# A change to a kernel

A Trainium2 kernel in raw Bass. Each change is traced through the code before it is run; then its result is given, and at the end why.

## The inputs

From the reference program:

~~~python
kernel_name = 'mk_gps_d1_gnn_r8_8fad8c'
~~~

The reference program's inputs, by name, type and shape:

~~~text
x: float32 [6250, 256]
src: int32 [200000]
dst: int32 [200000]
L0_gnn_W0: float32 [256, 256]
L0_gnn_att_src0: float32 [4, 64]
L0_gnn_att_dst0: float32 [4, 64]
L0_gnn_bias0: float32 [256]
L0_gnn_ln_g0: float32 [256]
L0_gnn_ln_b0: float32 [256]
L0_gnn_W1: float32 [256, 256]
L0_gnn_att_src1: float32 [4, 64]
L0_gnn_att_dst1: float32 [4, 64]
L0_gnn_bias1: float32 [256]
L0_gnn_ln_g1: float32 [256]
L0_gnn_ln_b1: float32 [256]
L0_gnn_W2: float32 [256, 256]
L0_gnn_att_src2: float32 [1, 256]
L0_gnn_att_dst2: float32 [1, 256]
L0_gnn_bias2: float32 [256]
L0_gnn_ln_g2: float32 [256]
L0_gnn_ln_b2: float32 [256]
L0_mix_Wqkv: float32 [768, 256]
L0_mix_ln1_g: float32 [256]
L0_mix_ln1_b: float32 [256]
L0_mix_W1: float32 [256, 256]
L0_mix_b1: float32 [256]
L0_mix_W2: float32 [256, 256]
L0_mix_b2: float32 [256]
L0_mix_ln2_g: float32 [256]
L0_mix_ln2_b: float32 [256]
L0_ffn_gamma: float32 [256]
L0_ffn_beta: float32 [256]
L0_ffn_Wr: float32 [256, 8]
L0_ffn_br: float32 [8]
L0_ffn_W1: float32 [8, 256, 512]
L0_ffn_b1: float32 [8, 512]
L0_ffn_W2: float32 [8, 512, 256]
L0_ffn_b2: float32 [8, 256]
~~~

## The kernel

This version passes the check below. Parts that the changes do not touch are left out, as marked.

~~~python
from contextlib import ExitStack
from itertools import zip_longest
import concourse.bass as bass
from concourse import mybir
F32 = mybir.dt.float32
BF16 = mybir.dt.bfloat16
I32 = mybir.dt.int32
ALU = mybir.AluOpType
ACT = mybir.ActivationFunctionType
AX = mybir.AxisListType
P = 128
N = 6250
C = 256
E = 200000
NB = -(-N // P)
TAIL = N - (NB - 1) * P
NPAD = NB * P
H = 4
D = C // H
RW = C + H
GE = 2 * P
TG = -(-E // GE)
WG = 8
# ... lines 24 to 27 left out
TC = -(-(TG + 1) // P)
# ... lines 29 to 31 left out
RING = 4
ROWS_SEEN = "a node block is at most NB - 1, as the walk clamps it"
class Chain:
    def __init__(self, eng, sem, base=0):
        self.eng, self.sem, self.base, self.n = eng, sem, base, 0
    def add(self, ins):
        ins.then_inc(self.sem, 1)
        self.n += 1
    def wait(self):
        self.eng.wait_ge(self.sem, self.base + self.n)
    def link(self, ins):
        self.add(ins)
        self.wait()
# ... lines 45 to 47 left out
class Phase:
# ... lines 49 to 58 left out
    def sb(self, name, shape, dt=F32):
        return self.ctx.enter_context(self.nc.sbuf_tensor(f"{self.name}_{name}", shape, dt))
    def ps(self, name, shape, dt=F32):
        return self.ctx.enter_context(self.nc.psum_tensor(f"{self.name}_{name}", shape, dt))
    def sem(self, name):
        self.sems.append(self.nc.alloc_semaphore(f"{self.name}_{name}"))
        return self.sems[-1]
    def block(self):
        return self.ctx.enter_context(self.nc.Block())
# ... lines 68 to 93 left out
        last = ph.sb("last", [P, GC, 2, P])
# ... lines 95 to 115 left out
        block = ph.block()
        rowT = -(-NG // 2)
        assert rowT <= 512
        flat = dr["dst_pad"].rearrange("t e -> (t e)")
# ... lines 120 to 208 left out
            ch.link(v.tensor_copy(st["words"][:, :], wordS[:, :]))
# ... lines 210 to 253 left out
def broadcast_row(vec):
    return vec.rearrange("(a n) -> a n", a=1).broadcast_to([P, vec.shape[0]])
# ... lines 256 to 262 left out
TILE_RING = 4
def over_ring(eng, step):
    assert NB % TILE_RING == 1
    for slot in range(TILE_RING):
        step(0, slot, False)
    with eng.Fori(1, NB // TILE_RING) as i:
        for slot in range(TILE_RING):
# ... lines 270 to 277 left out
def is_zero(i):
    return isinstance(i, int) and i == 0
def node_phase(nc, layer, st, io, dr):
    first, final = layer == 0, layer == 3
    acc, ADM, own = st["acc"], st["ADM"], st["own"]
    with Phase(nc, f"node{layer}") as ph:
        X = ph.sb("X", [P, TILE_RING, C])
        rows = ph.sb("rows", [P, TILE_RING, RW])
        prev = ph.sb("prev", [P, TILE_RING, C])
        mix = ph.sb("mix", [P, TILE_RING, C])
        O = ph.sb("O", [P, TILE_RING, C])
        Hn = ph.sb("Hn", [P, TILE_RING, C])
        hT = ph.sb("hT", [P, TILE_RING, 2, P])
# ... lines 291 to 298 left out
        WT = ph.sb("WT", [P, 2, C])
# ... lines 300 to 305 left out
        psA = [ph.ps(f"psA{k}", [P, 512]) for k in range(2)]
# ... lines 307 to 313 left out
        w_turned = ph.sem("w_turned")
        wT_ready = ph.sem("wT_ready")
# ... lines 316 to 332 left out
        block = ph.block()
# ... lines 334 to 501 left out
            def step(i, slot, last):
                following = iter(()) if last else gather_in(i + (slot + 1) // TILE_RING, (slot + 1) % TILE_RING, False)
                for _ in zip_longest(following, finish(i, slot, last)):
                    pass
# ... lines 506 to 568 left out
def edge_phase(nc, layer, st, dr):
    acc, ADM, ident, iota = st["acc"], st["ADM"], st["ident"], st["iota"]
    srcT, relT, lastT, words, rises = (st[n] for n in ("srcT", "relT", "lastT", "words", "rises"))
# ... lines 572 to 574 left out
    with Phase(nc, f"edges{layer}") as ph:
# ... lines 576 to 590 left out
        before = ph.sb("before", [P, H, WG])
        after = ph.sb("after", [P, H, WG])
# ... lines 593 to 610 left out
        gathered = [ph.sem(f"gathered{r}") for r in range(RING)]
# ... lines 612 to 632 left out
        summed = ph.sem("summed")
# ... lines 634 to 638 left out
        block = ph.block()
# ... lines 640 to 653 left out
        def exists(i, r, ahead):
            return not isinstance(i, int) or r + ahead < RING
# ... lines 656 to 664 left out
        def _(sp):
            def step(i, r, last):
                w = 4 * i + r
                sp.wait_ge(ran, w + 1)
                sp.dma_start(reset[:, r, :], dr["reset"].rearrange("g h j e -> (g h j) e")[bass.ds(w * S3, S3), :]
                             ).then_inc(reset_in[r], 16)
            over_windows(sp, step)
        @block.gpsimd
        def _(g):
            def step(i, r, last):
                w = 4 * i + r
                g.wait_ge(index_ready, w + 1)
                wait_apart(g, summed, WG * (w + 1), passed_pool)
                for s in range(WS):
                    g.indirect_dma_start(G[r][:, s, :], None, dr["rows"],
                                         bass.IndirectOffsetOnAxis(index[r][:, s:s + 1], 0)).then_inc(gathered[r], 16)
# ... lines 681 to 750 left out
        def _(pe):
# ... lines 752 to 783 left out
            def sums(w, r, groups):
                for g in groups:
# ... lines 786 to 793 left out
                    mm.then_inc(summed, 1)
# ... lines 795 to 803 left out
            def step(i, r, last):
                w = 4 * i + r
# ... lines 806 to 821 stand in the diff
        @block.vector
        def _(v):
            v.sem_inc(ran, RING)
            v.sem_inc(diff_ready, 2)
            v.sem_inc(added, BANKS)
            v.tensor_copy(identb[:, :], ident[:, :]).then_inc(consts, 1)
# ... lines 828 to 830 left out
            def onehots(w, r, c, again=True):
                if again and c == 0:
                    v.wait_ge(ohf_ready, 2 * (w - 2) + 2)
                rel = relT[:, bass.ds(w * WG + 2 * c, 2), :].rearrange("p g j -> p (g j)")
                v.tensor_tensor(OHb[r % 2][:, 4 * c:4 * c + 4, :], iota[:, :].unsqueeze(1).broadcast_to([P, 4, P]),
                                rel.unsqueeze(2).broadcast_to([P, 4, P]), ALU.is_equal).then_inc(oh_ready, 1)
            STEPS = 21
            def step_of(ch, ins):
                ch.add(ins)
                yield
                ch.wait()
            def split(ch, x, to, left, sem):
# ... lines 843 to 845 left out
                v.tensor_tensor(to[2], left, to[1], ALU.subtract).then_inc(sem, 1)
# ... lines 847 to 867 left out
            def maxima(w, r, ch):
# ... lines 869 to 874 left out
                flat = [t[:, :, :].rearrange("p h g -> p (h g)") for t in (here, before, after)]
# ... lines 876 to 908 left out
            def weigh(w, r, c):
                v.wait_ge(weights_ready, w + 1)
                g4 = G[r][:, 4 * c:4 * c + 4, :].rearrange("p s (h f) -> p (s h) f", h=H)
                v.tensor_tensor(g4[:, :, 0:D], g4[:, :, 0:D], g4[:, :, D:D + 1].broadcast_to([P, 4 * H, D]), ALU.mult
                                ).then_inc(weighed, 1)
            def fade_sums(w, b):
# ... lines 915 to 917 left out
                v.tensor_tensor(a, a, fade[:, :].unsqueeze(2).broadcast_to([P, H, D + 1]), ALU.mult).then_inc(faded, 1)
            def add(w, g, b):
                v.wait_ge(summed, WG * w + g + 1 + WG * RING)
# ... lines 921 to 926 left out
            for w in range(2):
                for c in range(4):
                    onehots(w, w, c, False)
            ch = scan(0, 0, 0)
            assert len(list(first_stage(0, 0, ch))) == 21
            def step(i, r, last):
                w = 4 * i + r
                n = (r + 1) % RING
                more = exists(i, r, 2)
# ... lines 936 to 984 stand in the diff
    with Phase(nc, name) as ph:
        stats = ph.sb("stats", [P, NB, 6])
# ... lines 987 to 999 left out
        block = ph.block()
        @block.sync
        def _(sp):
            if gain is not None:
                for n, vec in enumerate((gain, offset)):
                    sp.dma_start(vecs[:, n, :], broadcast_row(vec)).then_inc(vecs_in, 16)
        @block.gpsimd
        def _(g):
            g.memset(eps[:, :], LN_EPS).then_inc(eps_set, 1)
        @block.scalar
        def _(a):
            a.wait_ge(eps_set, 1)
            a.wait_ge(moments, NB)
            a.activation(sd[:, :], mv[:, :, 1], ACT.Sqrt, bias=eps[:, :]).then_inc(sd_ready, 1)
# ... lines 1014 to 1037 left out
def move_tiles(nc, name, to, of):
# ... lines 1039 to 1041 left out
        block = ph.block()
# ... lines 1043 to 1045 left out
        def _(v):
            if len(of.shape) == 2 and of.shape[0] == N:
                v.memset(to[:, NB - 1, :], 0.0).then_inc(cleared, 1)
# ... lines 1049 to 1061 left out
GH = P // M_D
def turn_weights(nc, name, w_dram, out, ident):
    rows = w_dram.shape[0]
    with Phase(nc, name) as ph:
        w = ph.sb("w", [P, rows // P, C])
        ps = [ph.ps(f"ps{k}", [P, 512]) for k in range(2)]
# ... lines 1068 to 1070 left out
        block = ph.block()
        @block.sync
        def _(sp):
            sp.dma_start(w[:, :, :], w_dram.rearrange("(r p) c -> p r c", p=P)).then_inc(w_in, 16)
        @block.tensor
        def _(pe):
            pe.wait_ge(w_in, 16)
            for r in range(rows // P):
                if r >= 2:
                    pe.wait_ge(copied, r - 1)
                for k in range(2):
                    mm = pe.transpose(ps[r % 2][:, k * P:(k + 1) * P], w[:, r, k * P:(k + 1) * P], ident[:, :])
                mm.then_inc(turned, 1)
        @block.vector
        def _(v):
            for r in range(rows // P):
                v.wait_ge(turned, r + 1)
                v.tensor_copy(out[:, :, r * P:(r + 1) * P], ps[r % 2][:, 0:C].rearrange("p (k o) -> p k o", k=2)
                              ).then_inc(copied, 1)
            v.wait_ge(copied, rows // P)
def tile_of(t, b):
    return t[:, bass.ds(b, 1), :].rearrange("p a c -> p (a c)")
def stage_tiles(g, buf, stage, staged, turned):
    def step(i, half, last):
        b = 2 * i + half
        g.wait_ge(turned, b + 1)
        g.tensor_copy(stage[:, half, :], tile_of(buf, b)).then_inc(staged, 1)
    over_tiles(g, step)
def turn_tile(pe, stage, half, ps, ident):
# ... lines 1100 to 1106 stand in the diff
        stage = ph.sb("stage", [P, 2, C])
        xs = ph.sb("xs", [P, 2, C])
        low = ph.sb("low", [P, 2, C])
# ... lines 1110 to 1112 left out
        psA = [ph.ps(f"psA{k}", [P, 512]) for k in range(2)]
        psK = [ph.ps(f"psK{k}", [P, 512]) for k in range(2)]
        psV = [ph.ps(f"psV{k}", [P, 512]) for k in range(2)]
        staged = ph.sem("staged")
        turned = ph.sem("turned")
        xT_ready = ph.sem("xT_ready")
# ... lines 1119 to 1121 left out
        v_ready = ph.sem("v_ready")
        kp_ready = ph.sem("kp_ready")
        outer = ph.sem("outer")
# ... lines 1125 to 1133 stand in the diff
        @block.tensor
        def _(pe):
            for s in (turned, kv_ready, outer):
                pe.sem_inc(s, 2)
            pe.wait_ge(ones_set, 1)
            def keys_values(b, half):
                pe.wait_ge(staged, b + 1)
                pe.wait_ge(xT_ready, b + 1)
                turn_tile(pe, stage, half, psA[half], ident).then_inc(turned, 1)
                pe.wait_ge(xT_ready, b + 3)
# ... lines 1144 to 1208 left out
def mix_queries(nc, st, XN, WT, KV):
    ident = st["ident"]
    with Phase(nc, "queries") as ph:
        stage = ph.sb("stage", [P, 2, C])
        xs = ph.sb("xs", [P, 2, C])
# ... lines 1214 to 1218 left out
        psA = [ph.ps(f"psA{k}", [P, 512]) for k in range(2)]
        psQ = [ph.ps(f"psQ{k}", [P, 512]) for k in range(2)]
        psT = [ph.ps(f"psT{k}", [P, 512]) for k in range(2)]
        staged = ph.sem("staged")
        turned = ph.sem("turned")
        xT_ready = ph.sem("xT_ready")
# ... lines 1225 to 1231 left out
        block = ph.block()
        KW = P + GH
        @block.gpsimd
        def _(g):
            stage_tiles(g, XN, stage, staged, turned)
# ... lines 1237 to 1259 left out
            def step(i, half, last):
                b = 2 * i + half
                if not last:
                    queries(b + 1, 1 - half)
                reads(b, half)
# ... lines 1265 to 1307 left out
            def step(i, half, last):
                b = 2 * i + half
                if not last:
                    feature(b + 1, 1 - half)
                result(b, half)
            over_tiles(v, step)
            v.wait_ge(mixed, NB + 2)
def mix_mlp(nc, st, io, XN, W1T, W2T):
    ident = st["ident"]
    with Phase(nc, "mlp") as ph:
        stage = ph.sb("stage", [P, 2, C])
        xs = ph.sb("xs", [P, 2, C])
        hs = ph.sb("hs", [P, 2, C])
        b1 = ph.sb("b1", [P, 2])
        b2 = ph.sb("b2", [P, C])
        t = ph.sb("t", [P, 2, C])
        psA = [ph.ps(f"psA{k}", [P, 512]) for k in range(2)]
        psH = [ph.ps(f"psH{k}", [P, 512]) for k in range(2)]
        psY = [ph.ps(f"psY{k}", [P, 512]) for k in range(2)]
        biases_in = ph.sem("biases_in")
        staged = ph.sem("staged")
        turned = ph.sem("turned")
        xT_ready = ph.sem("xT_ready")
        hidden = ph.sem("hidden")
        gelu_ready = ph.sem("gelu_ready")
        y_ready = ph.sem("y_ready")
        biased = ph.sem("biased")
        added = ph.sem("added")
        block = ph.block()
        @block.sync
        def _(sp):
            with nc.allow_non_contiguous_dma(reason="256 words, once"):
                sp.dma_start(b1[:, :], io["mix_b1"].rearrange("(k p) -> p k", p=P)).then_inc(biases_in, 16)
            sp.dma_start(b2[:, :], broadcast_row(io["mix_b2"])).then_inc(biases_in, 16)
        @block.gpsimd
        def _(g):
            stage_tiles(g, XN, stage, staged, turned)
        @block.tensor
        def _(pe):
            for s in (turned, hidden, y_ready):
                pe.sem_inc(s, 2)
            def up(b, half):
# ... lines 1350 to 1359 left out
            def down(b, half):
                pe.wait_ge(gelu_ready, b + 3)
                pe.wait_ge(biased, b + 1)
                for k in range(2):
                    mm = pe.matmul(psY[half][:, 0:C], hs[:, half, k * P:(k + 1) * P], W2T[:, k, :],
                                   start=(k == 0), stop=(k == 1))
                mm.then_inc(y_ready, 1)
            up(0, 0)
            def step(i, half, last):
                b = 2 * i + half
                if not last:
                    up(b + 1, 1 - half)
                down(b, half)
            over_tiles(pe, step)
        @block.scalar
        def _(a):
# ... lines 1376 to 1378 left out
            def turn(b, half):
# ... lines 1380 to 1383 left out
            def step(i, half, last):
# ... lines 1385 to 1387 left out
                a.wait_ge(hidden, b + 3)
                a.wait_ge(y_ready, b + 1)
                for g in range(2):
                    ins = a.activation(hs[:, half, g * P:(g + 1) * P], psH[half][:, g * P:(g + 1) * P], ACT.Gelu,
                                       bias=b1[:, g:g + 1])
                ins.then_inc(gelu_ready, 1)
            over_tiles(a, step)
        @block.vector
        def _(v):
            v.sem_inc(biased, 2)
            v.sem_inc(added, 1)
            v.wait_ge(biases_in, 32)
            def step(i, half, last):
                b = 2 * i + half
                v.wait_ge(y_ready, b + 3)
                v.wait_ge(added, b + 1)
                v.tensor_tensor(t[:, half, :], psY[half][:, 0:C], b2[:, :], ALU.add).then_inc(biased, 1)
                v.wait_ge(biased, b + 3)
                v.wait_ge(staged, b + 1)
                v.tensor_tensor(tile_of(XN, b), tile_of(XN, b), t[:, half, :], ALU.add).then_inc(added, 1)
            over_tiles(v, step)
            v.wait_ge(added, NB + 1)
# ... lines 1410 to 1417 stand in the diff
        xs = ph.sb("xs", [P, 2, C])
        Wr = ph.sb("Wr", [P, 2, EX])
        br = ph.sb("br", [P, EX])
        lg = ph.sb("lg", [P, NB, EX])
        top = ph.sb("top", [P, NB, 8])
# ... lines 1423 to 1438 stand in the diff
        found = ph.sem("found")
        chain = ph.sem("chain")
        gap_ready = ph.sem("gap_ready")
        exp_ready = ph.sem("exp_ready")
        block = ph.block()
        @block.sync
# ... lines 1445 to 1453 stand in the diff
                pe.sem_inc(s, 2)
            pe.wait_ge(router_in, 32)
# ... lines 1456 to 1462 stand in the diff
                for k in range(2):
                    mm = pe.matmul(psL[half][:, 0:EX], xs[:, half, k * P:(k + 1) * P], Wr[:, k, :],
# ... lines 1465 to 1481 stand in the diff
        @block.vector
        def _(v):
            v.sem_inc(biased, 2)
            v.wait_ge(router_in, 32)
            def step(i, half, last):
                b = 2 * i + half
                v.wait_ge(logits, b + 3)
                v.tensor_tensor(tile_of(lg, b), psL[half][:, 0:EX], br[:, :], ALU.add).then_inc(biased, 1)
# ... lines 1490 to 1496 left out
            v.tensor_tensor(gap[:, :], top[:, :, 1], top[:, :, 0], ALU.subtract).then_inc(gap_ready, 1)
            v.wait_ge(found, NB)
            ch = Chain(v, chain)
            ch.link(v.tensor_copy(topf[:, :, :], topi[:, :, 0:2]))
            v.wait_ge(exp_ready, 1)
            ch.link(v.tensor_scalar(den[:, :], w[:, :, 1], 1.0, None, ALU.add))
            ch.link(v.reciprocal(den[:, :], den[:, :]))
            ch.add(v.tensor_copy(w[:, :, 0], den[:, :]))
            ch.link(v.tensor_tensor(w[:, :, 1], w[:, :, 1], den[:, :], ALU.mult))
            places = iota[:, 0:EX].unsqueeze(1).broadcast_to([P, NB, EX])
# ... lines 1507 to 1670 stand in the diff
        st = {"ident": sb("ident", [P, P]), "iota": sb("iota", [P, P])}
        with ExitStack() as inner:
            def sbi(name, shape, dt=F32):
                return inner.enter_context(nc.sbuf_tensor(name, shape, dt))
            for n in ("srcT", "relT", "lastT"):
                st[n] = sbi(n, [P, NG, 2])
            st["words"] = sbi("words", [P, NW], I32)
            st["rises"] = sbi("rises", [P, NW, 2, H * WG], BF16)
            prepare_walk(nc, io["src"], io["dst"], st, dr)
            with ExitStack() as mx:
                XN = mx.enter_context(nc.sbuf_tensor("XN", [P, NB, C], F32))
                WT = mx.enter_context(nc.sbuf_tensor("WT", [P, 2, 3 * C], F32))
                W1T = mx.enter_context(nc.sbuf_tensor("W1T", [P, 2, C], F32))
                W2T = mx.enter_context(nc.sbuf_tensor("W2T", [P, 2, C], F32))
                KV = mx.enter_context(nc.sbuf_tensor("KV", [P, 2, P + GH], F32))
                turn_weights(nc, "turn_qkv", io["mix_Wqkv"], WT, st["ident"])
                turn_weights(nc, "turn_w1", io["mix_W1"], W1T, st["ident"])
# ... lines 1688 to 1694 stand in the diff
                normalize_tiles(nc, "norm_mix2", XN, io["mix_ln2_g"], io["mix_ln2_b"])
                move_tiles(nc, "store_mix", dr["mix"], XN)
            st["acc"] = sbi("acc", [P, NB, RW])
            st["ADM"] = sbi("ADM", [P, NB, 2 * H])
            st["own"] = sbi("own", [P, NB, H])
            node_phase(nc, 0, st, io, dr)
# ... lines 1701 to 1714 stand in the diff
_INS = ["x", "src", "dst"] + _GNN + _MIX + _FFN
def kernel(**inputs):
    import numpy as _np
# ... lines 1718 to 1720 left out
    arrays, io = {}, {}
    for name in _INS:
# ... lines 1723 to 1725 left out
        io[short] = nc.dram_tensor(f"in_{name}", a.shape, mybir.dt.from_np(a.dtype), kind="ExternalInput").ap()
# ... lines 1727 to 1730 left out
~~~

## The check

Each version is built for the chip and then run in the instruction-level simulator with its race detector on. The run must end, and the outputs must be finite and agree with the reference within bounds. A version can fail by a data race, a semaphore race, a deadlock, NaN or inf, wrong values, a read of memory that it has not written, or a refusal by the build. The simulator fills memory that was never written with NaN and refuses most reads of bytes that still belong to an earlier tile.

## Change 1, to the kernel above

~~~diff
--- before.py
+++ after.py
@@ -806,16 +806,17 @@
                 n = (r + 1) % RING
                 if not last:
                     turn_run(w + 1)
-                sums(w, r, range(0, 3))
+                sums(w, r, range(0, 1))
                 if not last:
                     segments(w + 1, n)
-                sums(w, r, range(3, 6))
+                sums(w, r, range(1, 4))
                 if exists(i, r, 2):
                     turn_scores(w + 2, r)
+                if exists(i, r, 2):
                     turn_onehots(w + 2, r, 0)
                 if not last:
                     spread(w + 1, n)
-                sums(w, r, range(6, WG))
+                sums(w, r, range(4, 8))
                 if exists(i, r, 2):
                     turn_onehots(w + 2, r, 1)
             over_windows(pe, step)
@@ -936,49 +937,39 @@
                 stage = iter(())
                 if not last:
                     stage = first_stage(w + 1, n, scan(w + 1, i + (r + 1) // RING, n))
+                def first(steps):
+                    for _ in range(steps):
+                        next(stage, None)
                 this = blocks_of(v, w)
                 weigh(w, r, 0)
-                next(stage, None)
+                first(5)
+                weigh(w, r, 1)
                 b = next(this)
                 fade_sums(w, b)
-                next(stage, None)
-                weigh(w, r, 1)
-                next(stage, None)
+                first(2)
                 add(w, 0, b)
-                next(stage, None)
+                first(2)
+                if more:
+                    onehots(w + 2, r, 0)
+                first(2)
                 add(w, 1, next(this))
-                next(stage, None)
+                first(2)
+                if more:
+                    onehots(w + 2, r, 1)
+                first(2)
+                if more:
+                    onehots(w + 2, r, 2)
+                first(2)
                 weigh(w, r, 2)
                 add(w, 2, next(this))
-                next(stage, None)
+                first(4)
+                weigh(w, r, 3)
                 add(w, 3, next(this))
-                next(stage, None)
-                if more:
-                    onehots(w + 2, r, 0)
-                next(stage, None)
-                weigh(w, r, 3)
-                next(stage, None)
-                if more:
-                    onehots(w + 2, r, 1)
-                next(stage, None)
                 add(w, 4, next(this))
-                next(stage, None)
-                next(stage, None)
-                if more:
-                    onehots(w + 2, r, 2)
-                next(stage, None)
-                add(w, 5, next(this))
-                next(stage, None)
-                next(stage, None)
-                next(stage, None)
-                next(stage, None)
                 if more:
                     onehots(w + 2, r, 3)
-                next(stage, None)
-                add(w, 6, next(this))
-                for _ in stage:
-                    pass
-                add(w, 7, next(this))
+                for g in range(5, WG):
+                    add(w, g, next(this))
             over_windows(v, step)
             v.wait_ge(added, WG * NW + BANKS)
 def normalize_tiles(nc, name, buf, gain, offset):
@@ -1100,7 +1091,7 @@
     for k in range(2):
         mm = pe.transpose(ps[:, k * P:(k + 1) * P], stage[:, half, k * P:(k + 1) * P], ident[:, :])
     return mm
-def mix_keys(nc, st, XN, WT, KV):
+def mix_keys(nc, st, XN, WT, KV, xslot):
     ident = st["ident"]
     VW = P + 2
     with Phase(nc, "keys") as ph:
@@ -1125,9 +1116,21 @@
         ones_set = ph.sem("ones_set")
         cleared = ph.sem("cleared")
         kv_out = ph.sem("kv_out")
+        zeros = ph.sb("zeros", [P, 8 * C])
+        zeros_set = ph.sem("zeros_set")
+        slots_cleared = ph.sem("slots_cleared")
         block = ph.block()
+        @block.sync
+        def _(sp):
+            sp.wait_ge(zeros_set, 1)
+            for t in range(0, NT, 8):
+                k = min(8, NT - t)
+                sp.dma_start(xslot[t * P:(t + k) * P, :].rearrange("(p k) c -> p (k c)", p=P), zeros[:, 0:k * C]
+                             ).then_inc(slots_cleared, 16)
+            sp.wait_ge(slots_cleared, 16 * (-(-NT // 8)))
         @block.gpsimd
         def _(g):
+            g.memset(zeros[:, :], 0.0).then_inc(zeros_set, 1)
             g.memset(v1[:, :, :, P:VW], 1.0).then_inc(ones_set, 1)
             g.memset(KV[:, :, :], 0.0).then_inc(cleared, 1)
             stage_tiles(g, XN, stage, staged, turned)
@@ -1410,8 +1413,8 @@
 EX = 8
 FH = 512
 HC = FH // P
-GT = 4
-def route(nc, st, io, XN, xT, wts):
+NT = (2 * N + EX * (P - 1)) // P
+def route(nc, st, io, XN, W1, W2, b1, b2, wts, slots, owner, dr):
     ident, iota = st["ident"], st["iota"]
     with Phase(nc, "route") as ph:
         stage = ph.sb("stage", [P, 2, C])
@@ -1423,16 +1426,38 @@
         topi = ph.sb("topi", [P, NB, 8], mybir.dt.uint32)
         topf = ph.sb("topf", [P, NB, 2])
         gap = ph.sb("gap", [P, NB])
-        w = ph.sb("w", [P, NB, 2])
+        w = wts
+        upper = ph.sb("upper", [P, P])
+        upperb = ph.sb("upperb", [P, P], BF16)
+        onesb = ph.sb("onesb", [P, P], BF16)
+        valid = ph.sb("valid", [P, 1])
+        chosen = ph.sb("chosen", [P, EX, NB], BF16)
+        go_on = ph.sb("go_on", [P, EX, NB])
+        total = ph.sb("total", [P, EX, NB])
+        upto = ph.sb("upto", [P, EX, NB])
+        place = ph.sb("place", [P, EX, NB])
+        tilesF = ph.sb("tilesF", [P, EX])
+        tilesI = ph.sb("tilesI", [P, EX], I32)
+        ends = ph.sb("ends", [P, EX])
+        starts = ph.sb("starts", [P, EX])
+        slotF = ph.sb("slotF", [P, 2, NB])
+        ownerF = ph.sb("ownerF", [P, NT])
         den = ph.sb("den", [P, NB])
         pick = ph.sb("pick", [P, 2, NB, EX])
         psA = [ph.ps(f"psA{k}", [P, 512]) for k in range(2)]
         psL = [ph.ps(f"psL{k}", [P, 512]) for k in range(2)]
+        psR = ph.ps("psR", [P, 512])
+        psC = ph.ps("psC", [P, 512])
         router_in = ph.sem("router_in")
         staged = ph.sem("staged")
         turned = ph.sem("turned")
         xT_ready = ph.sem("xT_ready")
-        kept = ph.sem("kept")
+        shapes = ph.sem("shapes")
+        chosen_ready = ph.sem("chosen_ready")
+        ranked = ph.sem("ranked")
+        slots_ready = ph.sem("slots_ready")
+        scattered = ph.sem("scattered")
+        experts_in = ph.sem("experts_in")
         logits = ph.sem("logits")
         biased = ph.sem("biased")
         topped = ph.sem("topped")
@@ -1445,9 +1470,29 @@
         def _(sp):
             sp.dma_start(Wr[:, :, :], io["ffn_Wr"].rearrange("(k p) e -> p k e", p=P)).then_inc(router_in, 16)
             sp.dma_start(br[:, :], broadcast_row(io["ffn_br"])).then_inc(router_in, 16)
+            for e in range(EX):
+                sp.dma_start(W1[:, e, :, :], io["ffn_W1"][e].rearrange("(k p) f -> p k f", p=P)).then_inc(experts_in, 16)
+                sp.dma_start(W2[:, e, :, :], io["ffn_W2"][e].rearrange("(c p) o -> p c o", p=P)).then_inc(experts_in, 16)
+                sp.dma_start(b1[:, e, :], broadcast_row(io["ffn_b1"][e])).then_inc(experts_in, 16)
+                sp.dma_start(b2[:, e, :], broadcast_row(io["ffn_b2"][e])).then_inc(experts_in, 16)
+            sp.wait_ge(experts_in, 16 * 4 * EX)
         @block.gpsimd
         def _(g):
+            g.memset(upper[:, :], 1.0).then_inc(shapes, 1)
+            g.memset(valid[:, :], 1.0).then_inc(shapes, 1)
+            g.wait_ge(shapes, 2)
+            g.affine_select(out=upper[:, :], in_=upper[:, :], compare_op=ALU.is_ge, fill=0.0,
+                            base=-1, pattern=[[1, P]], channel_multiplier=-1).then_inc(shapes, 1)
+            g.affine_select(out=valid[:, :], in_=valid[:, :], compare_op=ALU.is_ge, fill=0.0,
+                            base=TAIL - 1, pattern=[[0, 1]], channel_multiplier=-1).then_inc(shapes, 1)
             stage_tiles(g, XN, stage, staged, turned)
+            g.wait_ge(slots_ready, 2)
+            for b in range(NB):
+                n = TAIL if b == NB - 1 else P
+                for k in range(2):
+                    g.indirect_dma_start(dr["xslot"], bass.IndirectOffsetOnAxis(slots[0:n, k, b:b + 1], 0),
+                                         XN[0:n, b, :], None).then_inc(scattered, 16)
+            g.wait_ge(scattered, 16 * 2 * NB)
         @block.tensor
         def _(pe):
             for s in (turned, logits):
@@ -1456,7 +1501,7 @@
             def step(i, half, last):
                 b = 2 * i + half
                 pe.wait_ge(staged, b + 1)
-                pe.wait_ge(kept, b - 1 + 2)
+                pe.wait_ge(xT_ready, b + 1)
                 turn_tile(pe, stage, half, psA[half], ident).then_inc(turned, 1)
                 pe.wait_ge(xT_ready, b + 3)
                 pe.wait_ge(biased, b + 1)
@@ -1465,17 +1510,18 @@
                                    start=(k == 0), stop=(k == 1))
                 mm.then_inc(logits, 1)
             over_tiles(pe, step)
+            pe.wait_ge(chosen_ready, 1)
+            flat = chosen[:, :, :].rearrange("p e b -> p (e b)")
+            pe.matmul(psR[:, 0:EX * NB], upperb[:, :], flat, start=True, stop=True)
+            pe.matmul(psC[:, 0:EX * NB], onesb[:, :], flat, start=True, stop=True).then_inc(ranked, 1)
         @block.scalar
         def _(a):
             a.sem_inc(xT_ready, 2)
-            a.sem_inc(kept, 2)
             def step(i, half, last):
                 b = 2 * i + half
                 a.wait_ge(turned, b + 3)
                 a.wait_ge(logits, b + 1)
                 a.activation(xs[:, half, :], psA[half][:, 0:C], ACT.Copy).then_inc(xT_ready, 1)
-                a.activation(xT[:, :, bass.ds(b * P, P)], psA[half][:, 0:C].rearrange("p (k t) -> p k t", k=2), ACT.Copy
-                             ).then_inc(kept, 1)
             over_tiles(a, step)
             a.wait_ge(gap_ready, 1)
             a.activation(w[:, :, 1], gap[:, :], ACT.Exp).then_inc(exp_ready, 1)
@@ -1507,164 +1553,232 @@
             for k in range(2):
                 ch.add(v.tensor_tensor(pick[:, k, :, :], places, topf[:, :, k:k + 1].broadcast_to([P, NB, EX]), ALU.is_equal))
             ch.wait()
+            v.wait_ge(shapes, 4)
             for k in range(2):
-                ch.add(v.tensor_tensor(pick[:, k, :, :], pick[:, k, :, :], w[:, :, k:k + 1].broadcast_to([P, NB, EX]), ALU.mult))
-            ch.wait()
-            ch.link(v.tensor_tensor(wts[:, :, :], pick[:, 0, :, :], pick[:, 1, :, :], ALU.add))
-def experts(nc, st, io, xT, wts, dr, out):
+                ch.add(v.tensor_scalar(pick[:, k, NB - 1, :], pick[:, k, NB - 1, :], valid[:, :], None, ALU.mult))
+            ch.add(v.tensor_copy(upperb[:, :], upper[:, :]))
+            ch.add(v.memset(onesb[:, :], 1.0))
+            ch.link(v.memset(go_on[:, :, 1:NB], 1.0))
+            ch.link(v.memset(go_on[:, :, 0:1], 0.0))
+            v.tensor_tensor(chosen[:, :, :].rearrange("p e b -> p b e"), pick[:, 0, :, :], pick[:, 1, :, :], ALU.add
+                            ).then_inc(chosen_ready, 1)
+            v.wait_ge(ranked, 1)
+            flat = [t[:, :, :].rearrange("p e b -> p (e b)") for t in (go_on, total, upto, place)]
+            ch.link(v.tensor_copy(flat[1], psC[:, 0:EX * NB]))
+            ch.link(v.tensor_tensor_scan(flat[2], flat[0], flat[1], 0.0, ALU.mult, ALU.add))
+            ch.link(v.tensor_scalar(tilesF[:, :], upto[:, :, NB - 1], float(P - 1), None, ALU.add))
+            ch.link(v.tensor_copy(tilesI[:, :], tilesF[:, :]))
+            ch.link(v.tensor_scalar(tilesI[:, :], tilesI[:, :], 7, None, ALU.arith_shift_right))
+            ch.link(v.tensor_copy(tilesF[:, :], tilesI[:, :]))
+            ch.link(v.tensor_tensor_scan(ends[:, :], go_on[:, 0, 1:EX + 1], tilesF[:, :], 0.0, ALU.mult, ALU.add))
+            ch.link(v.tensor_tensor(starts[:, :], ends[:, :], tilesF[:, :], ALU.subtract))
+            ch.link(v.tensor_scalar(starts[:, :], starts[:, :], float(P), None, ALU.mult))
+            ch.link(v.tensor_tensor(flat[3], flat[2], flat[1], ALU.subtract))
+            ch.link(v.tensor_tensor(flat[3], flat[3], psR[:, 0:EX * NB], ALU.add))
+            ch.link(v.tensor_tensor(place[:, :, :], place[:, :, :], starts[:, :].unsqueeze(2).broadcast_to([P, EX, NB]), ALU.add))
+            for k in range(2):
+                ch.link(v.tensor_tensor(pick[:, k, :, :], pick[:, k, :, :], place[:, :, :].rearrange("p e b -> p b e"), ALU.mult))
+                ch.link(v.tensor_reduce(slotF[:, k, :], pick[:, k, :, :], AX.X, ALU.add))
+                v.tensor_copy(slots[:, k, :], slotF[:, k, :]).then_inc(slots_ready, 1)
+            ch.link(v.tensor_scalar(ownerF[:, :], iota[:, 0:NT], ends[:, 0:1], None, ALU.is_ge))
+            for e in range(1, EX - 1):
+                ch.link(v.scalar_tensor_tensor(out=ownerF[:, :], in0=iota[:, 0:NT], scalar=ends[:, e:e + 1], in1=ownerF[:, :],
+                                               op0=ALU.is_ge, op1=ALU.add))
+            ch.link(v.tensor_copy(owner[:, :], ownerF[:, :]))
+def experts(nc, st, W1, W2, b1, b2, owner, dr):
     ident = st["ident"]
     with Phase(nc, "experts") as ph:
-        W1 = ph.sb("W1", [P, EX, 2, FH])
-        W2 = ph.sb("W2", [P, EX, HC, C])
-        b1 = ph.sb("b1", [P, EX, HC])
-        b2 = ph.sb("b2", [EX, C])
-        wst = ph.sb("wst", [P, GT, EX])
-        wT = ph.sb("wT", [EX, GT * P])
-        hT = ph.sb("hT", [P, 2, HC, GT * P])
-        Y = ph.sb("Y", [P, 2, GT, C])
-        X2 = ph.sb("X2", [P, 2, GT, C])
-        psH = [ph.ps(f"psH{k}", [P, 512]) for k in range(HC)]
-        psY = [ph.ps(f"psY{k}", [P, 512]) for k in range(GT)]
-        w1_in = ph.sem("w1_in")
-        w2_in = ph.sem("w2_in")
-        x2_in = [ph.sem(f"x2_in{k}") for k in range(2)]
-        staged = ph.sem("staged")
-        w_turned = ph.sem("w_turned")
-        wT_ready = ph.sem("wT_ready")
-        hidden = ph.sem("hidden")
-        gelu_ready = ph.sem("gelu_ready")
-        y_ready = ph.sem("y_ready")
-        y_read = ph.sem("y_read")
-        stored = ph.sem("stored")
-        y_out = [ph.sem(f"y_out{k}") for k in range(2)]
+        X = ph.sb("X", [P, TILE_RING, C])
+        xs = ph.sb("xs", [P, 2, C])
+        hid = ph.sb("hid", [P, 2, FH])
+        gel = ph.sb("gel", [P, 2, FH])
+        hT = ph.sb("hT", [P, 2, FH])
+        Y = ph.sb("Y", [P, TILE_RING, C])
+        psX = [ph.ps(f"psX{k}", [P, 512]) for k in range(2)]
+        psH = [ph.ps(f"psH{k}", [P, 512]) for k in range(2)]
+        psT = [ph.ps(f"psT{k}", [P, 512]) for k in range(2)]
+        psY = [ph.ps(f"psY{k}", [P, 512]) for k in range(2)]
+        x_in = [ph.sem(f"x_in{k}") for k in range(TILE_RING)]
+        y_out = [ph.sem(f"y_out{k}") for k in range(TILE_RING)]
+        x_turned2 = ph.sem("x_turned2")
+        xs_ready2 = ph.sem("xs_ready2")
+        up2 = ph.sem("up2")
+        hid_ready2 = ph.sem("hid_ready2")
+        gel_ready2 = ph.sem("gel_ready2")
+        h_turned2 = ph.sem("h_turned2")
+        hT_ready2 = ph.sem("hT_ready2")
+        down2 = ph.sem("down2")
+        y_ready2 = ph.sem("y_ready2")
         block = ph.block()
-        FULL = NB // GT
-        assert NB % GT == 1 and FULL % 2 == 0
-        R = EX + 1
-        def over_groups(eng, step):
-            with eng.Fori(0, FULL // 2) as i:
-                step(i, 0, GT)
-                step(i, 1, GT)
-            step(FULL // 2, 0, 1)
+        assert NT % TILE_RING == 1
+        def over_slots(eng, step):
+            for slot in range(TILE_RING):
+                step(0, slot, False)
+            with eng.Fori(1, NT // TILE_RING) as i:
+                for slot in range(TILE_RING):
+                    step(i, slot, False)
+            step(NT // TILE_RING, 0, True)
+        def owner_of(eng, j):
+            return eng.value_load(owner[0:1, bass.ds(j, 1)], min_val=0, max_val=EX - 1)
         @block.sync
         def _(sp):
-            for e in range(EX):
-                sp.dma_start(W1[:, e, :, :], io["ffn_W1"][e].rearrange("(k p) f -> p k f", p=P)).then_inc(w1_in, 16)
-            with nc.allow_non_contiguous_dma(reason="4096 words, once"):
-                sp.dma_start(b1[:, :, :], io["ffn_b1"].rearrange("e (c p) -> p e c", p=P)).then_inc(w1_in, 16)
-            sp.dma_start(b2[:, :], io["ffn_b2"]).then_inc(w2_in, 16)
-            for e in range(EX):
-                sp.dma_start(W2[:, e, :, :], io["ffn_W2"][e].rearrange("(c p) o -> p c o", p=P)).then_inc(w2_in, 16)
-            def step(i, half, nt):
-                q = 2 * i + half
-                sp.wait_ge(stored, q + 1)
-                sp.dma_start(X2[:, half, 0:nt, :], dr["x2"][bass.ds(q * GT * P, nt * P), :].rearrange("(t p) c -> p t c", p=P)
-                             ).then_inc(x2_in[half], 16)
-            over_groups(sp, step)
+            def step(i, slot, last):
+                j = TILE_RING * i + slot
+                if not is_zero(i):
+                    sp.wait_ge(x_turned2, j - 1)
+                sp.dma_start(X[:, slot, :], dr["xslot"][bass.ds(j * P, P), :]).then_inc(x_in[slot], 16)
+            over_slots(sp, step)
         @block.gpsimd
         def _(g):
-            g.sem_inc(stored, 2)
-            def step(i, half, nt):
-                q = 2 * i + half
-                g.wait_ge(w_turned, q + 1)
-                g.tensor_copy(wst[:, 0:nt, :], wts[:, bass.ds(q * GT, nt), :]).then_inc(staged, 1)
-                g.wait_ge(y_read, (q + 1) * R * GT + 1 if nt == GT else q * R * GT + R + 1)
-                if nt == GT:
-                    g.dma_start(out[bass.ds(q * GT * P, GT * P), :].rearrange("(t p) c -> p t c", p=P), Y[:, half, :, :]
-                                ).then_inc(y_out[half], 16)
-                else:
-                    g.dma_start(out[(NB - 1) * P:N, :], Y[0:TAIL, half, 0, :]).then_inc(y_out[half], 16)
-                g.wait_ge(y_out[half], 16 * (i + 1))
-                g.sem_inc(stored, 1)
-            over_groups(g, step)
+            def step(i, slot, last):
+                j = TILE_RING * i + slot
+                g.wait_ge(y_ready2, j + 3)
+                g.dma_start(dr["yslot"][bass.ds(j * P, P), :], Y[:, slot, :]).then_inc(y_out[slot], 16)
+            over_slots(g, step)
+            for slot in range(TILE_RING):
+                g.wait_ge(y_out[slot], 16 * (NT // TILE_RING + (slot == 0)))
         @block.tensor
         def _(pe):
-            pe.sem_inc(w_turned, 1)
-            pe.sem_inc(y_ready, 1)
-            pe.wait_ge(w1_in, 16 * (EX + 1))
-            pe.wait_ge(w2_in, 16 * (EX + 1))
-            def step(i, half, nt):
-                q = 2 * i + half
-                h0 = q * EX * HC
-                y0 = q * R * GT + 1
-                def up(e):
-                    for c in range(HC):
-                        pe.wait_ge(gelu_ready, h0 + e * HC + c + 1)
-                        if e == 0:
-                            pe.wait_ge(wT_ready, q + 1)
-                        for k in range(2):
-                            mm = pe.matmul(psH[c][:, 0:nt * P], W1[:, e, k, c * P:(c + 1) * P],
-                                           xT[:, k, bass.ds(q * GT * P, nt * P)], start=(k == 0), stop=(k == 1))
-                        mm.then_inc(hidden, 1)
-                def down(e):
-                    pe.wait_ge(gelu_ready, h0 + (e + 2) * HC)
-                    for t in range(nt):
-                        pe.wait_ge(y_read, y0 + (e + 1) * nt + t + 1 - nt)
-                        for c in range(HC):
-                            mm = pe.matmul(psY[t][:, 0:C], hT[:, e % 2, c, t * P:(t + 1) * P], W2[:, e, c, :],
-                                           start=(c == 0), stop=(c == HC - 1))
-                        mm.then_inc(y_ready, 1)
-                pe.wait_ge(staged, q + 1)
-                pe.wait_ge(gelu_ready, h0 + HC)
-                for t in range(nt):
-                    mm = pe.transpose(psH[0][0:EX, t * P:(t + 1) * P], wst[:, t, :], ident[:, :])
-                mm.then_inc(w_turned, 1)
-                pe.wait_ge(wT_ready, q + 1)
-                pe.wait_ge(y_read, y0)
-                for t in range(nt):
-                    pe.matmul(psY[t][:, 0:C], wT[:, t * P:(t + 1) * P], b2[:, :], start=True, stop=True).then_inc(y_ready, 1)
-                up(0)
-                for e in range(1, EX):
-                    up(e)
-                    down(e - 1)
-                down(EX - 1)
-            over_groups(pe, step)
+            for s in (x_turned2, up2, h_turned2, down2):
+                pe.sem_inc(s, 2)
+            def turn_x(i, slot):
+                j = TILE_RING * i + slot
+                pe.wait_ge(x_in[slot], 16 * (i + 1))
+                pe.wait_ge(xs_ready2, j + 1)
+                for k in range(2):
+                    mm = pe.transpose(psX[slot % 2][:, k * P:(k + 1) * P], X[:, slot, k * P:(k + 1) * P], ident[:, :])
+                mm.then_inc(x_turned2, 1)
+            def up(j, slot, e):
+                pe.wait_ge(xs_ready2, j + 3)
+                pe.wait_ge(hid_ready2, j + 1)
+                for k in range(2):
+                    mm = pe.matmul(psH[slot % 2][:, :], xs[:, slot % 2, k * P:(k + 1) * P],
+                                   W1[:, bass.ds(e, 1), k, :].rearrange("p a f -> p (a f)"), start=(k == 0), stop=(k == 1))
+                mm.then_inc(up2, 1)
+            def turn_h(j, slot):
+                pe.wait_ge(gel_ready2, j + 3)
+                pe.wait_ge(hT_ready2, j + 1)
+                for c in range(HC):
+                    mm = pe.transpose(psT[slot % 2][:, c * P:(c + 1) * P], gel[:, slot % 2, c * P:(c + 1) * P], ident[:, :])
+                mm.then_inc(h_turned2, 1)
+            def down(j, slot, e):
+                pe.wait_ge(hT_ready2, j + 3)
+                pe.wait_ge(y_ready2, j + 1)
+                for c in range(HC):
+                    mm = pe.matmul(psY[slot % 2][:, 0:C], hT[:, slot % 2, c * P:(c + 1) * P],
+                                   W2[:, bass.ds(e, 1), c, :].rearrange("p a o -> p (a o)"), start=(c == 0), stop=(c == HC - 1))
+                mm.then_inc(down2, 1)
+            turn_x(0, 0)
+            turn_x(0, 1)
+            up(0, 0, owner_of(pe, 0))
+            def step(i, slot, turn):
+                j = TILE_RING * i + slot
+                up(j + 1, slot + 1, owner_of(pe, j + 1))
+                turn_h(j, slot)
+                if turn:
+                    turn_x(i + (slot + 2) // TILE_RING, (slot + 2) % TILE_RING)
+                down(j, slot, owner_of(pe, j))
+            for slot in range(TILE_RING):
+                step(0, slot, True)
+            with pe.Fori(1, NT // TILE_RING - 1) as i:
+                for slot in range(TILE_RING):
+                    step(i, slot, True)
+            for slot in range(TILE_RING):
+                step(NT // TILE_RING - 1, slot, slot < TILE_RING - 1)
+            turn_h(NT - 1, 0)
+            down(NT - 1, 0, owner_of(pe, NT - 1))
         @block.scalar
         def _(a):
-            a.sem_inc(gelu_ready, HC)
-            a.wait_ge(w1_in, 16 * (EX + 1))
-            def step(i, half, nt):
-                q = 2 * i + half
-                h0 = q * EX * HC
-                y0 = q * R * GT + 1
-                a.wait_ge(w_turned, q + 2)
-                a.wait_ge(y_ready, y0)
-                a.activation(wT[:, 0:nt * P], psH[0][0:EX, 0:nt * P], ACT.Copy).then_inc(wT_ready, 1)
-                for e in range(EX):
-                    if e >= 2:
-                        a.wait_ge(y_ready, y0 + e * nt)
-                    for c in range(HC):
-                        a.wait_ge(hidden, h0 + e * HC + c + 1)
-                        a.activation(hT[:, e % 2, c, 0:nt * P], psH[c][:, 0:nt * P], ACT.Gelu, bias=b1[:, e, c:c + 1]
-                                     ).then_inc(gelu_ready, 1)
-            over_groups(a, step)
+            a.sem_inc(xs_ready2, 2)
+            a.sem_inc(gel_ready2, 2)
+            def copy_x(i, slot):
+                j = TILE_RING * i + slot
+                a.wait_ge(x_turned2, j + 3)
+                a.wait_ge(up2, j + 1)
+                a.activation(xs[:, slot % 2, :], psX[slot % 2][:, 0:C], ACT.Copy).then_inc(xs_ready2, 1)
+            def gelu(i, slot):
+                j = TILE_RING * i + slot
+                a.wait_ge(hid_ready2, j + 3)
+                a.wait_ge(h_turned2, j + 1)
+                a.activation(gel[:, slot % 2, :], hid[:, slot % 2, :], ACT.Gelu).then_inc(gel_ready2, 1)
+            copy_x(0, 0)
+            def step(i, slot, last):
+                if not last:
+                    copy_x(i + (slot + 1) // TILE_RING, (slot + 1) % TILE_RING)
+                gelu(i, slot)
+            over_slots(a, step)
         @block.vector
         def _(v):
-            v.sem_inc(y_read, 1)
-            def step(i, half, nt):
-                q = 2 * i + half
-                y0 = q * R * GT + 1
-                v.wait_ge(x2_in[half], 16 * (i + 1))
-                v.wait_ge(stored, q + 1)
-                for e in range(-1, EX):
-                    for t in range(nt):
-                        v.wait_ge(y_ready, y0 + (e + 1) * nt + t + 1)
-                        y = Y[:, half, t, :]
-                        if e < 0:
-                            ins = v.tensor_tensor(y, psY[t][:, 0:C], X2[:, half, t, :], ALU.add)
-                        else:
-                            v.wait_ge(y_read, y0 + e * nt + t + 1)
-                            ins = v.scalar_tensor_tensor(out=y, in0=psY[t][:, 0:C],
-                                                         scalar=wts[:, bass.ds(q * GT + t, 1), e:e + 1].rearrange("p a b -> p (a b)"),
-                                                         in1=y, op0=ALU.mult, op1=ALU.add)
-                        ins.then_inc(y_read, 1)
-            over_groups(v, step)
+            for s in (hid_ready2, hT_ready2, y_ready2):
+                v.sem_inc(s, 2)
+            def bias(j, slot, e):
+                v.wait_ge(up2, j + 3)
+                v.wait_ge(gel_ready2, j + 1)
+                v.tensor_tensor(hid[:, slot % 2, :], psH[slot % 2][:, :],
+                                b1[:, bass.ds(e, 1), :].rearrange("p a f -> p (a f)"), ALU.add).then_inc(hid_ready2, 1)
+            def copy_h(j, slot):
+                v.wait_ge(h_turned2, j + 3)
+                v.wait_ge(down2, j + 1)
+                v.tensor_copy(hT[:, slot % 2, :], psT[slot % 2][:, :]).then_inc(hT_ready2, 1)
+            def result(i, j, slot, e):
+                v.wait_ge(down2, j + 3)
+                if not is_zero(i):
+                    v.wait_ge(y_out[slot], 16 * i)
+                v.tensor_tensor(Y[:, slot, :], psY[slot % 2][:, 0:C],
+                                b2[:, bass.ds(e, 1), :].rearrange("p a o -> p (a o)"), ALU.add).then_inc(y_ready2, 1)
+            bias(0, 0, owner_of(v, 0))
+            def step(i, slot, last):
+                j = TILE_RING * i + slot
+                if not last:
+                    bias(j + 1, slot + 1, owner_of(v, j + 1))
+                copy_h(j, slot)
+                result(i, j, slot, owner_of(v, j))
+            over_slots(v, step)
+def combine(nc, wts, slots, dr, out):
+    with Phase(nc, "combine") as ph:
+        X2 = ph.sb("X2", [P, NB, C])
+        Y = ph.sb("Y", [P, TILE_RING, 2, C])
+        x2_in = ph.sem("x2_in")
+        gathered = [ph.sem(f"gathered{k}") for k in range(TILE_RING)]
+        first = ph.sem("first")
+        summed = ph.sem("summed")
+        stored = ph.sem("stored")
+        block = ph.block()
+        @block.gpsimd
+        def _(g):
+            for b in range(NB):
+                if b >= TILE_RING:
+                    g.wait_ge(summed, b - TILE_RING + 1)
+                for k in range(2):
+                    n = TAIL if b == NB - 1 else P
+                    g.indirect_dma_start(Y[0:n, b % TILE_RING, k, :], None, dr["yslot"],
+                                         bass.IndirectOffsetOnAxis(slots[0:n, k, b:b + 1], 0)).then_inc(gathered[b % TILE_RING], 16)
+        @block.vector
+        def _(v):
+            v.wait_ge(x2_in, 16)
+            for b in range(NB):
+                n = TAIL if b == NB - 1 else P
+                v.wait_ge(gathered[b % TILE_RING], 32 * (b // TILE_RING + 1))
+                for k in range(2):
+                    if k == 1:
+                        v.wait_ge(first, b + 1)
+                    v.scalar_tensor_tensor(out=X2[0:n, b, :], in0=Y[0:n, b % TILE_RING, k, :], scalar=wts[0:n, b, k:k + 1],
+                                           in1=X2[0:n, b, :], op0=ALU.mult, op1=ALU.add).then_inc(summed if k else first, 1)
+        @block.sync
+        def _(sp):
+            sp.dma_start(X2[:, :, :], dr["x2"].rearrange("(b p) c -> p b c", p=P)).then_inc(x2_in, 16)
+            for b in range(NB):
+                n = TAIL if b == NB - 1 else P
+                sp.wait_ge(summed, b + 1)
+                sp.dma_start(out[b * P:b * P + n, :], X2[0:n, b, :]).then_inc(stored, 16)
+            sp.wait_ge(stored, 16 * NB)
 def build(nc, io, out):
     def dram(name, shape, dt=F32):
         return nc.dram_tensor(name, shape, dt, kind="Internal").ap()
     dr = {"src_pad": dram("src_pad", (TG + 1, GE), I32), "dst_pad": dram("dst_pad", (TG + 1, GE), I32),
           "reset": dram("reset", (NG, H, 2, P), BF16), "rows": dram("rows", (NPAD, RW)),
-          "h": dram("h", (NPAD, C)), "mix": dram("mix", (NPAD, C)), "x2": dram("x2", (NPAD, C))}
+          "h": dram("h", (NPAD, C)), "mix": dram("mix", (NPAD, C)), "x2": dram("x2", (NPAD, C)),
+          "xslot": dram("xslot", (NT * P, C)), "yslot": dram("yslot", (NT * P, C))}
     with ExitStack() as ctx:
         def sb(name, shape, dt=F32):
             return ctx.enter_context(nc.sbuf_tensor(name, shape, dt))
@@ -1688,7 +1802,7 @@
                 turn_weights(nc, "turn_w2", io["mix_W2"], W2T, st["ident"])
                 move_tiles(nc, "load_x", XN, io["x"])
                 normalize_tiles(nc, "norm_x", XN, None, None)
-                mix_keys(nc, st, XN, WT, KV)
+                mix_keys(nc, st, XN, WT, KV, dr["xslot"])
                 mix_queries(nc, st, XN, WT, KV)
                 normalize_tiles(nc, "norm_mix1", XN, io["mix_ln1_g"], io["mix_ln1_b"])
                 mix_mlp(nc, st, io, XN, W1T, W2T)
@@ -1701,14 +1815,21 @@
             for layer in range(3):
                 edge_phase(nc, layer, st, dr)
                 node_phase(nc, layer + 1, st, io, dr)
-        xT = sb("xT", [P, 2, NPAD])
-        wts = sb("wts", [P, NB, EX])
-        with nc.sbuf_tensor("XF", [P, NB, C], F32) as XF:
-            move_tiles(nc, "load_x2", XF, dr["x2"])
-            normalize_tiles(nc, "norm_x2", XF, None, None)
-            normalize_tiles(nc, "norm_ffn", XF, io["ffn_gamma"], io["ffn_beta"])
-            route(nc, st, io, XF, xT, wts)
-        experts(nc, st, io, xT, wts, dr, out)
+        wts = sb("wts", [P, NB, 2])
+        slots = sb("slots", [P, 2, NB], I32)
+        owner = sb("owner", [P, NT], I32)
+        with ExitStack() as ffn:
+            W1 = ffn.enter_context(nc.sbuf_tensor("W1", [P, EX, 2, FH], F32))
+            W2 = ffn.enter_context(nc.sbuf_tensor("W2", [P, EX, HC, C], F32))
+            b1 = ffn.enter_context(nc.sbuf_tensor("b1", [P, EX, FH], F32))
+            b2 = ffn.enter_context(nc.sbuf_tensor("b2", [P, EX, C], F32))
+            with nc.sbuf_tensor("XF", [P, NB, C], F32) as XF:
+                move_tiles(nc, "load_x2", XF, dr["x2"])
+                normalize_tiles(nc, "norm_x2", XF, None, None)
+                normalize_tiles(nc, "norm_ffn", XF, io["ffn_gamma"], io["ffn_beta"])
+                route(nc, st, io, XF, W1, W2, b1, b2, wts, slots, owner, dr)
+            experts(nc, st, W1, W2, b1, b2, owner, dr)
+        combine(nc, wts, slots, dr, out)
 _GNN = [f"L0_gnn_{n}{layer}" for layer in range(3) for n in ("W", "att_src", "att_dst", "bias", "ln_g", "ln_b")]
 _MIX = [f"L0_mix_{n}" for n in ("Wqkv", "ln1_g", "ln1_b", "W1", "b1", "W2", "b2", "ln2_g", "ln2_b")]
 _FFN = [f"L0_ffn_{n}" for n in ("gamma", "beta", "Wr", "br", "W1", "b1", "W2", "b2")]
~~~

### Trace

1. Hunks in order.
- Edge PE step: `sums` regrouped 1/3/4; `turn_onehots` unchanged in position.
- Edge VectorE step: `weigh`, `add`, `onehots` reordered; the stage advances by `first(n)`; the drain `for _ in stage` is removed.
- `mix_keys`: new `zeros` [P, 2048], `zeros_set`, `slots_cleared`; SP clears `xslot`.
- `NT = (12500 + 1016) // 128 = 105`.
- `route`: `w = wts`; `psR`, `psC`; expert weights loaded; `kept` removed; `slots`, `owner` computed; scatter of XN to `xslot`.
- `experts`: rewritten over 105 slot tiles, eight PSUM banks, X/Y rings of 4.
- `combine`: gathers `yslot`, adds into X2, stores `out`.
- `build`: new DRAM tensors, W1/W2/b1/b2 live around XF.

2. Stage count. The calls give 5+2+2+2+2+2+2+4 = 21 `next`, matching `len(list(first_stage(...))) == 21`. `step_of` yields after `ch.add` and before `ch.wait()`, so code after the 21st yield no longer runs for w ≥ 1. The tail of `first_stage` is left out.

3. Edge order. PE `sums(w, r, range(1, 4))` covers groups 1 to 3; VectorE now issues `weigh(w, r, 2)` after 17 stage steps and `add(w, 1)`. With two subtiles per group and four per `weigh` chunk, groups 1 to 3 need chunks 0 and 1, both issued in the first 5 steps; groups 4 to 7 follow `spread` and need chunks 2 and 3. The waits inside `sums`, `segments`, `spread` and `first_stage` are left out, so no cycle can be formed here.

4. Clearing `xslot`. t = 0, 8, …, 104 gives 14 DMAs, the last with k = 1; the wait is 16·14 = 224. `zeros_set` orders the memset before them, and the final wait completes them long before the scatter.

5. SBUF in `route`, per partition: W1 32768, W2 32768, b1 16384, b2 8192, XF 50176, persistent about 2.3 KiB, phase tiles about 20 KiB: roughly 163 KiB, well under 208. PSUM: 2+2+1+1 = 6 banks. `experts` takes 2·4 = 8 banks exactly.

6. Replacement of `kept`. PE tile b overwrites `psA[half]` after the copy of b−2; that copy lifts `xT_ready` to 2 + (b−1) = b+1, which is the new wait. The Copy is now the only reader.

7. Shapes. `shapes` reaches 2 by two memsets, then 4; VectorE waits 4. `upper` keeps j − p − 1 ≥ 0, so `psR[j]` counts tokens in partitions p < j. `valid` keeps p ≤ 105, TAIL = 6250 − 6144 = 106. `chosen` is written after two `link`s, so the masked picks, `upperb` and `onesb` are complete before `chosen_ready`. `ranked` rides on the second matmul; the Trainium skill, "TensorE: Matmul & The Clock Gate", states matmuls finish in program order, so `psR` is covered. Outputs are 392 columns; 0/1 values are exact in bf16.

8. Slot arithmetic. `go_on` is 0 at b = 0, so the scan restarts per expert. tiles = (count+127) >> 7; their sum is at most 105. place = starts + (upto − total) + psR is unique per token and below 13440. `ownerF` sums is_ge over e = 0..6, range 0..7. `slotF[:, k]` is linked before its copy; `slots_ready` reaches 2 and GpSimd waits 2. The add into `flat[3]` has one PSUM input. The scatter final wait is 16·98, all DMAs, rows disjoint.

9. Load ring in `experts`. SP for j ≥ 4 waits `x_turned2 ≥ j−1`; 2 + (j−3) is reached after `turn_x(j−4)`, the last reader of that slot. The same wait follows PE's pass of `x_in[slot] ≥ 16i`, so the next increment is ordered behind it. At j = 104: wait 103, `turn_x(100)` done, `x_in[0]` reaches 16·27.

10. PE sequence. Prologue turns 0, 1 and up(0). Steps j = 0..103: `Fori(1, 25)` covers 4..99, the tail 100..103 turns 102, 103, 104 and skips 105. Deadlock test at j = 0: up(1) needs `xs_ready2 ≥ 4` (copy_x(1): `x_turned2 ≥ 4`, `up2 ≥ 2`, met); turn_h(0) needs gelu(0), which needs bias(0), which needs up(0). ACT order copy_x(j+1), gelu(j): copy_x(j+1) needs turn_x(j+1), issued in PE step j−1. VectorE bias(j+1) needs up(j+1) and gelu(j−1); copy_h(j) and result(j) follow PE's turn_h(j), down(j). No cycle appears.

11. Two-deep buffers. Each writer waits count j+1 on the reader of j−2: psX/`xs_ready2`, xs/`up2`, psH/`hid_ready2`, hid/`gel_ready2`, gel/`h_turned2`, psT/`hT_ready2`, hT/`down2`, psY/`y_ready2`. Each reader waits j+3. `Y[:, slot]` waits `y_out[slot] ≥ 16i`, and the next store waits `y_ready2 ≥ j+3`, behind it. Final waits: slot 0 27 stores, others 26. Layouts: xs is [c, token] as lhsT, psH [token, 512], b1 broadcast by row; hT chunks against `W2[:, e, c, :]` agree.

12. The dynamic slices `W1[:, bass.ds(e, 1), k, :]` are the moving operand; `value_load` reads `owner`, written in the previous phase. The Trainium skill does not say how PE handles `value_load`; the phase boundary code is left out.

13. `combine`. `gathered[slot]` takes two DMAs, waited at the full 32·(b//4+1); the next pair is issued after `summed ≥ b−3`, behind that wait. k = 1 waits `first ≥ b+1`. X2 loads all NPAD rows of `dr["x2"]`; the removed code did the same at q = 12 (128 rows), and the writer of the pad rows is left out. Compute and stores use only n = 106 rows at b = 48. `wts[:, :, 0]` and `[:, :, 1]` match pick 0 and 1.

14. Semaphore `stored`: 49 DMAs share it with one final wait at 784. `experts_in`: 32 DMAs, one wait at 512 on SP. Neither has an intermediate wait.

15. Weighing. The printed routing, expert and combine code closes on every count. The open places are step 2 (a skipped trailing wait or instruction in `first_stage`), step 3 (ordering against hidden waits) and builder acceptance of `value_load` and dynamic operands. None is shown as a fault by printed lines. The riskiest new printed access is the scatter reading `slots`, closed by `g.wait_ge(slots_ready, 2)`. The forecast is a pass, with a race, a deadlock in the edge phase or a build refusal as the main risks.

Verdict before the run: it passes the check (chance of passing: 57 in 100).

### Result

The version passed the check.

## Why change 1 passed

A near version failed with a data race:

~~~text
PsumBankConflict: PSUM bank conflict (core 0): Activation READ(experts_psX) and the earlier PE WRITE(experts_psX) both use PSUM bank 0, partitions 0-31, and nothing orders them: the earlier instruction is PE instruction #42577 and engine Activation is only synchronized with PE instructions through #42575.
Prior Instruction I-25925 :  PE Matmult out=[dt.float32@experts_psX_set+384:[[512, 128], [1, 128]]] in=[dt.float32@ident_set:[[128, 128], [1, 128]], dt.float32@experts_X_set+384:[[1024, 128], [1, 128]]] start_tensor_calc=True stop_tensor_calc=True is_transpose=True tile_size=(128, 128) tile_position=(0, 0)  update:S[experts_x_turned2]++1
[cut]
~~~

From that version to this one:

~~~diff
--- before.py
+++ after.py
@@ -1595,5 +1595,5 @@
         hT = ph.sb("hT", [P, 2, FH])
         Y = ph.sb("Y", [P, TILE_RING, C])
-        psX = ph.ps("psX", [P, 2, C])
+        psX = [ph.ps(f"psX{k}", [P, 512]) for k in range(2)]
         psH = [ph.ps(f"psH{k}", [P, 512]) for k in range(2)]
         psT = [ph.ps(f"psT{k}", [P, 512]) for k in range(2)]
@@ -1647,5 +1647,5 @@
                 pe.wait_ge(xs_ready2, j + 1)
                 for k in range(2):
-                    mm = pe.transpose(psX[:, slot % 2, k * P:(k + 1) * P], X[:, slot, k * P:(k + 1) * P], ident[:, :])
+                    mm = pe.transpose(psX[slot % 2][:, k * P:(k + 1) * P], X[:, slot, k * P:(k + 1) * P], ident[:, :])
                 mm.then_inc(x_turned2, 1)
             def up(j, slot, e):
@@ -1696,5 +1696,5 @@
                 a.wait_ge(x_turned2, j + 3)
                 a.wait_ge(up2, j + 1)
-                a.activation(xs[:, slot % 2, :], psX[:, slot % 2, :], ACT.Copy).then_inc(xs_ready2, 1)
+                a.activation(xs[:, slot % 2, :], psX[slot % 2][:, 0:C], ACT.Copy).then_inc(xs_ready2, 1)
             def gelu(i, slot):
                 j = TILE_RING * i + slot
~~~

The tightest place is `psX` in `experts`. PE issues `turn_x(0, 0)` and `turn_x(0, 1)` back to back. ScalarE's `copy_x(0, 0)` waits `a.wait_ge(x_turned2, j + 3)`, a count of 3, which is met once tile 0 is turned, and `a.wait_ge(up2, j + 1)`, a count of 1, which PE's opening `pe.sem_inc(s, 2)` already meets. The read of tile 0 is therefore unordered against the write of tile 1.

The rule comes from the Trainium skill, "PSUM — Partial Sum Buffer": two engines must not touch one bank and quadrant at once, even at different columns. The message applies the same rule.

The near version declared `psX = ph.ps("psX", [P, 2, C])`. That is 2·256·4 = 2048 bytes per partition, one bank holding both halves. The message names a PE write at `experts_psX_set+384`, which is 256 + 128: half 1, `k = 1`, the transpose that increments `x_turned2`. Activation was synchronized through #42575 but not #42577. The pair is likely `copy_x(0, 0)` against the last transpose of `turn_x(0, 1)`.

The waits are the same in both versions. What protects this one is `psX = [ph.ps(f"psX{k}", [P, 512]) for k in range(2)]`: each half fills its own 2 KiB bank. The j+1 and j+3 waits then order reuse within a bank. The version was not run on the chip.

The trace in hindsight. The forecast was right, though the bank hazard between the two halves of `psX` was never tested. Steps 10 and 11 decided it: their waits recount correctly, and they suffice because each half owns a bank, which step 5 only counted as eight banks.

Step 5's "roughly 163 KiB" is high: the printed tiles sum to 164356 bytes, about 160.5 KiB, still under 208.

Steps 2, 3, 12 and 13 rested on left-out lines. The pass settles them for the build and simulator: the removed drain, the reordered edge steps, `value_load` with dynamic slices, and the pad rows of `x2`.

To carry over. When a change adds a double-buffered PSUM tile that PE writes while ScalarE or VectorE reads the other half, compute each half's bank: waits counted per half are enough only if the halves lie in different banks or quadrants.
